# A change to a kernel

A Trainium2 kernel in raw Bass. Each change is traced through the code before it is run; then its result is given, and at the end why.

## The kernel

This version passes the check below. Parts that the changes do not touch are left out, as marked.

~~~python
from contextlib import ExitStack
import numpy as np
import concourse.bass as bass
from concourse import mybir
from concourse.bass import ds
F32 = mybir.dt.float32
BF16 = mybir.dt.bfloat16
I32 = mybir.dt.int32
ALU = mybir.AluOpType
ACT = mybir.ActivationFunctionType
AX = mybir.AxisListType
NT, P, D = 16, 128, 128
# ... lines 13 to 18 left out
NE, PS = 64, 32
E = NE * PS
EC_N = E // P
FF, R = 512, 16
FC = FF // P
LN_EPS = 1e-5
# ... lines 25 to 29 left out
def build(nc, a, out):
    ctx = ExitStack()
    with ctx:
        def sb(name, shape, dt=F32):
            return ctx.enter_context(nc.sbuf_tensor(name, shape, dt))
        def sem(name):
            return ctx.enter_context(nc.semaphore(name))
        bank = ctx.enter_context(nc.psum_tensor("bank", [P, 8, 512], F32))
        arena = sb("arena", [P, NT * E])
        X = sb("X", [P, NT, D])
        slots = sb("slots", [P, 2, E])
# ... lines 41 to 47 stand in the diff
        mean_w = sb("mean_w", [P, P])
        hmask = sb("hmask", [P, NH])
        selcol = sb("selcol", [P, NS])
        mhalf = sb("mhalf", [P, 16])
        xs = sb("xs", [P, 2, D])
        xr = sb("xr", [P, 2, D])
        xT = sb("xT", [P, 2, 256])
        lny = sb("lny", [P, 2, GT, D])
        lnst = sb("lnst", [P, 2, GT, 6])
        lnmv = sb("lnmv", [P, 2, GT, 2])
        lnve = sb("lnve", [P, 2, GT])
        lnrs = sb("lnrs", [P, 2, GT])
        wa = sb("wa", [P, 2, 4, D])
        ab = sb("ab", [P, 2, 3])
# ... lines 62 to 72 stand in the diff
            off[0] += cols
            assert off[0] <= NT * E
            return v if dt == F32 else v.bitcast(dt)
        xconv = carve(NC * NT * P).rearrange("p (c n) -> p c n", c=NC)
        sz = carve(NC * NT * P).rearrange("p (c n) -> p c n", c=NC)
        dt_all = carve(NC * NT * P).rearrange("p (c n) -> p c n", c=NC)
        dtx_all = carve(NC * NT * P).rearrange("p (c n) -> p c n", c=NC)
        dA = carve(2 * 4 * GW).rearrange("p (b n) -> p b n", b=2)
        dBx = carve(2 * 4 * GW).rearrange("p (b n) -> p b n", b=2)
        Bs = carve(NT * P // 2, BF16)
# ... lines 83 to 117 left out
        on = carve(2 * D).rearrange("p (b n) -> p b n", b=2)
        oT = carve(2 * D).rearrange("p (b n) -> p b n", b=2)
        wraw = carve(4 * D).rearrange("p (i n) -> p i n", i=4)
        top_attn = off[0]
        EC = arena[:, :].rearrange("p (t e) -> p t e", t=NT)
        xtl = slotsT[:, 0, :, :]
# ... lines 124 to 132 stand in the diff
        rd = carve(2 * NH * P).rearrange("p (b h n) -> p b h n", b=2, h=NH)
        qkT = carve(2 * 2 * D).rearrange("p (b n) -> p b n", b=2)
        vpad = carve(2 * NH * 32).rearrange("p (b h n) -> p b h n", b=2, h=NH)
# ... lines 136 to 166 left out
        hT = carve(2 * FC * GW).rearrange("p (b c n) -> p b c n", b=2, c=FC)
        ld_const, ld_x, ld_mamba, ld_attn, ld_moe = (sem(f"ld_{n}") for n in ("const", "x", "mamba", "attn", "moe"))
        ld_eb, ld_ret, ld_xa1, ld_ffn = (sem(f"ld_{n}") for n in ("eb", "ret", "xa1", "ffn"))
        ld_xs4 = [sem("ld_xs4_0"), sem("ld_xs4_1")]
        ld_ctx = [sem("ld_ctx0"), sem("ld_ctx1")]
        ld_mask = [sem("ld_mask0"), sem("ld_mask1")]
        ld_ew = [sem(f"ld_ew{i}") for i in range(4)]
        stored = sem("stored")
        set_v, set_p, set_w = sem("set_v"), sem("set_p"), sem("set_w")
        lny_s, lnst_s, lnmv_s, lnve_s, lnrs_s, x_ready = (sem(n) for n in ("ln_y", "ln_stats", "ln_mv", "ln_ve", "ln_rstd", "x_ready"))
        m_tr, m_xT, m_mm, m_silu, m_silz = (sem(f"m_{n}") for n in ("tr", "xT", "mm", "silu", "silz"))
        m_wx, m_dtin, m_bs, m_dtp, m_abs, m_ln1, m_relu, m_dt, m_dtx = (sem(f"m_{n}") for n in ("wx", "dtin", "bs", "dtp", "abs", "ln", "relu", "dt", "dtx"))
        m_dA, m_dz, m_B, m_dBx, m_h, m_sum, m_y, m_o, m_A = (sem(f"m_{n}") for n in ("dA", "dz", "B", "dBx", "h", "sum", "y", "o", "A"))
        m_e, m_split = sem("m_e"), sem("m_split")
        a_xs, a_xr, a_tr, a_xT, a_qkv, a_qk, a_v, a_kexp, a_mb, a_esc = (sem(f"a_{n}") for n in ("xs", "xr", "tr", "xT", "qkv", "qk", "v", "kexp", "mb", "esc"))
# ... lines 182 to 189 stand in the diff
        f_w, f_wp, f_wt, f_wc, f_xs, f_tr, f_xT, f_h, f_g, f_o = (sem(f"f_{n}") for n in ("w", "wp", "wt", "wc", "xs", "tr", "xT", "h", "g", "o"))
        passed_dve, passed_act, passed_pool = sem("passed_dve"), sem("passed_act"), sem("passed_pool")
        block = ctx.enter_context(nc.Block())
        def tile(buf, t, k=1):
            v = buf[:, ds(t, k), :]
            return v.rearrange("p a n -> p (a n)") if k == 1 else v
# ... lines 196 to 206 left out
        def steps(eng, step):
# ... lines 208 to 212 left out
            for t in range(NT - 4, NT + 1):
                step(t // 2, t % 2)
        def ok(t):
            return not isinstance(t, int) or 0 <= t < NT
        def bc(ap, n):
            return ap.to_broadcast([ap.shape[0], ap.shape[1], n])
        def mid(ap, n):
            return ap.unsqueeze(1).to_broadcast([ap.shape[0], n, ap.shape[1]])
        def num(x):
            return isinstance(x, int)
        @block.sync
# ... lines 224 to 229 stand in the diff
            sp.dma_start(w_in, a["L0_attn_W_in"]).then_inc(ld_mamba, 16)
            sp.dma_start(cwb.rearrange("p d k -> p (d k)"),
                         a["L0_attn_conv_w"].rearrange("d k -> (d k)").partition_broadcast(P)).then_inc(ld_mamba, 16)
            for dst, name in ((convb, "L0_attn_conv_b"), (bdt, "L0_attn_b_dt"), (Dv, "L0_attn_D")):
                sp.dma_start(dst, a[name].rearrange("(c p) -> p c", p=P), allow_slow_non_contiguous=True).then_inc(ld_mamba, 16)
# ... lines 235 to 242 left out
            sp.dma_start(X[:, :, :], xt).then_inc(ld_x, 16)
            for g in range(2, G):
                sp.wait_ge(m_tr, g - 1)
                sp.dma_start(xs4[:, g % 2, :, :], xt[:, GT * g:GT * g + GT, :]).then_inc(ld_xs4[g % 2], 16)
            for i, n in enumerate(("Wq", "Wk", "Wv", "Wo")):
                sp.dma_start(wa[:, 0, i, :], a["L0_xattn_" + n]).then_inc(ld_attn, 16)
            for lay in range(2):
                for i, n in enumerate(("bq", "bk", "bv")):
                    sp.dma_start(ab[:, lay, i:i + 1], a[f"L{lay}_xattn_{n}"].rearrange("(p o) -> p o", o=1)).then_inc(ld_attn, 16)
                sp.dma_start(abr[:, lay, :], a[f"L{lay}_xattn_bo"].partition_broadcast(P)).then_inc(ld_attn, 16)
# ... lines 253 to 256 left out
            for row in (0, 64, 96):
                sp.dma_start(slots[row:row + 1, 0, :], pb_row).then_inc(ld_moe, 16)
            def attn_loads(lay):
                def step(j, par):
                    t, u = 2 * j + par, NT * lay + 2 * j + par
# ... lines 262 to 264 left out
                    if lay == 0:
                        if not (num(t) and t < 2):
                            sp.wait_ge(a_mb, t - 1)
# ... lines 268 to 282 stand in the diff
            sp.dma_start(kvl, a["L1_attn_past_kv"].rearrange("h d e -> (h d) e")).then_inc(ld_ret, 16)
            sp.dma_start(gnw, a["L1_attn_gn_weight"].partition_broadcast(P)).then_inc(ld_ret, 16)
            sp.dma_start(gnb, a["L1_attn_gn_bias"].partition_broadcast(P)).then_inc(ld_ret, 16)
# ... lines 286 to 288 left out
            sp.dma_start(bpr, a["L1_ffn_b_proj"].partition_broadcast(P)).then_inc(ld_ffn, 16)
# ... lines 290 to 298 left out
            for g in range(G):
                sp.wait_ge(x_ready, LN_FFN + g + 1)
                sp.dma_start(ot[:, GT * g:GT * g + GT, :], X[:, GT * g:GT * g + GT, :]).then_inc(stored, 16)
            sp.wait_ge(stored, 16 * OUT_DMAS)
        @block.gpsimd
        def _(pool):
            def ln_rstd(e, par, k):
                pool.wait_ge(lnmv_s, e + 1)
                pool.sem_inc(passed_pool, 1)
                pool.tensor_scalar(lnve[:, par, 0:k], lnmv[:, par, 0:k, 1], LN_EPS, None, ALU.add).then_inc(lnve_s, 1)
                pool.wait_ge(lnve_s, e + 1)
                pool.tensor_tensor(lnrs[:, par, 0:k], lnve[:, par, 0:k], mhalf[:, 0:k], ALU.pow).then_inc(lnrs_s, 1)
            pool.memset(mhalf[:, :], -0.5)
            pool.memset(mean_w[:, :], 1.0 / P)
            pool.memset(onesb[:, :], 1.0).then_inc(set_p, 1)
# ... lines 314 to 326 left out
            def attention(lay, ln0):
                def stage(t, par):
                    u = NT * lay + t
                    if not (num(u) and u < 2):
                        pool.wait_ge(a_tr, u - 1)
                    pool.tensor_copy(xs[:, par, :], tile(X, t)).then_inc(a_xs, 1)
# ... lines 333 to 335 left out
                def step(j, par):
                    t = 2 * j + par
                    u = NT * lay + t
                    if ok(t + 3):
                        stage(t + 3, 1 - par)
                    if ok(t):
                        if not (num(t) and t < 2):
                            pool.wait_ge(lny_s, ln0 + t - 1)
                        pool.tensor_tensor(xr[:, par, :], tile(X, t), abr[:, lay, :], ALU.add).then_inc(a_xr, 1)
                    if ok(t + 2):
                        pool.wait_ge(a_qk, u + 3)
                        if not (num(u) and u < 0):
                            pool.wait_ge(a_s, 2 * u + 2)
                        pool.tensor_tensor(kexp[:, par, :, :], mid(kT[:, par, :], NH), bc(hmask[:, :].unsqueeze(2), SK),
                                           ALU.mult).then_inc(a_kexp, 1)
# ... lines 351 to 397 stand in the diff
            pool.wait_ge(x_ready, LN_RET)
            pool.wait_ge(ld_ret, 16 * 5)
            def stage(t, par):
                if not (num(t) and t < 2):
                    pool.wait_ge(r_tr, t - 1)
                pool.tensor_copy(xs[:, par, :], tile(X, t)).then_inc(r_xs, 1)
            stage(0, 0)
            def step(j, par):
                t = 2 * j + par
                if ok(t + 3):
                    stage(t + 3, 1 - par)
                if ok(t):
                    if not (num(t) and t < 2):
                        pool.wait_ge(lny_s, LN_RET + t - 1)
                    pool.tensor_tensor(xr[:, par, :].rearrange("p (h e) -> p h e", e=HD), tile(X, t).rearrange("p (h e) -> p h e", e=HD),
                                       bc(gnb.unsqueeze(2), HD), ALU.add).then_inc(r_xr, 1)
                if ok(t + 2):
# ... lines 415 to 417 left out
                    pool.tensor_tensor(qexp[:, par, :, :], mid(qkT[:, par, 0:P], NH), bc(hmask[:, :].unsqueeze(2), P),
                                       ALU.mult).then_inc(r_qe, 1)
                if ok(t - 1):
                    pool.wait_ge(r_ve, t)
                    pool.tensor_tensor(gsc[:, 1 - par, 3:4], gsc[:, 1 - par, 2:3], mhalf[:, 0:1], ALU.pow).then_inc(r_rs, 1)
# ... lines 423 to 440 left out
        def _(act):
            A = act.activation
# ... lines 443 to 490 left out
            def attention(lay, ln0):
# ... lines 492 to 505 left out
                def step(j, par):
                    t = 2 * j + par
                    u = NT * lay + t
                    if ok(t + 2):
# ... lines 510 to 512 left out
                        act.copy(xT[:, par, 0:P + SK], bank[:, 1, 0:P + SK]).then_inc(a_xT, 1)
                    if ok(t + 1):
                        probs(u + 1, 1 - par, 0)
                    if ok(t - 1):
# ... lines 517 to 519 left out
                        act.copy(oT[:, 1 - par, :], bank[:, 1, 0:D]).then_inc(a_otc, 1)
                    if ok(t + 2):
# ... lines 522 to 526 left out
                        A(kT[:, par, :], bank[:, 0, P:P + SK], ACT.Identity, bias=ab[:, lay, 1:2]).then_inc(a_qk, 1)
# ... lines 528 to 532 left out
                    if ok(t):
# ... lines 534 to 538 left out
                        act.copy(poT[:, par, :, :], bank[:, 6, :].rearrange("p (r n) -> p r n", r=4)).then_inc(a_po, 1)
                steps(act, step)
            act.wait_ge(ld_attn, 16 * 12)
            attention(0, LN_XA0)
# ... lines 543 to 576 stand in the diff
                    for b in range(2):
                        act.wait_ge(c_tr, 4 * (t + 1) + b + 1)
                        if b == 0 and not (num(t) and t < 1):
                            act.wait_ge(c_y, t)
                        act.copy(slotsT[:, 1 - par, 4 * b:4 * b + 4, :], bank[:, b, :].rearrange("p (c n) -> p c n", c=4)).then_inc(c_ca, 1)
            steps(act, step)
            act.wait_ge(x_ready, LN_RET)
            def step(j, par):
                t = 2 * j + par
                if ok(t + 2):
# ... lines 587 to 589 left out
                    act.copy(xT[:, par, 0:P], bank[:, 1, 0:P]).then_inc(r_xT, 1)
# ... lines 591 to 595 left out
                    act.copy(qkT[:, par, :], bank[:, 0, 0:2 * P]).then_inc(r_qk, 1)
                if ok(t + 1):
# ... lines 598 to 600 left out
                    act.copy(crs[:, 1 - par, :], bank[:, 0, 3 * P:4 * P]).then_inc(r_crc, 1)
                if ok(t):
# ... lines 603 to 605 left out
                    act.copy(rpo[:, par, :, :], bank[:, 6, :].rearrange("p (r n) -> p r n", r=4)).then_inc(r_po, 1)
            steps(act, step)
            act.wait_ge(set_w, 7)
            act.copy(wa[:, 1, :, :], bank[:, 0, :].rearrange("p (i n) -> p i n", i=4)).then_inc(set_w, 1)
# ... lines 610 to 614 left out
            act.copy(bT[0:R, FF:FF + D], bank[0:R, 1, 0:D]).then_inc(f_wc, 1)
            act.wait_ge(f_wt, 3)
            act.copy(w1T, bank[:, 2, :]).then_inc(f_wc, 1)
            act.wait_ge(f_wt, 4)
            act.copy(w2T, bank[:, 3, :].rearrange("p (c n) -> p c n", c=FC)).then_inc(f_wc, 1)
            def step(j, par):
# ... lines 621 to 624 left out
                act.copy(fxT[:, par, :], bank[:, 0, :]).then_inc(f_xT, 1)
                for c in range(FC):
# ... lines 627 to 629 left out
                    A(hT[:, par, c, :], bank[:, 2 + c, :], ACT.Gelu, bias=bfcr[:, c:c + 1]).then_inc(f_g, 1)
            pairs(act, G, step)
        @block.vector
        def _(dve):
            TT, TS, STT, RED = dve.tensor_tensor, dve.tensor_scalar, dve.scalar_tensor_tensor, dve.tensor_reduce
            def ln_stats(e, par, acc, res, k):
                y = lny[:, par, 0:k, :] if k > 1 else lny[:, par, 0, :]
                TT(y, acc, res, ALU.add).then_inc(lny_s, 1)
                dve.wait_ge(lny_s, e + 1)
                for i in range(k):
                    ins = dve.bn_stats(lnst[:, par, i, :], lny[:, par, i, :])
                ins.then_inc(lnst_s, 1)
                dve.wait_ge(lnst_s, e + 1)
                dve.sem_inc(passed_dve, 1)
                for i in range(k):
                    ins = dve.bn_aggr(lnmv[:, par, i, :], lnst[:, par, i, :])
                ins.then_inc(lnmv_s, 1)
            def ln_norm(e, par, t, k):
                dve.wait_ge(lnrs_s, e + 1)
                for i in range(k):
                    ins = TS(tile(X, t + i), lny[:, par, i, :], lnmv[:, par, i, 0:1], lnrs[:, par, i:i + 1], ALU.subtract, ALU.mult)
# ... lines 651 to 657 stand in the diff
            for k in range(KC):
                ins = TT(wk[:, k, :], w_in[:, 0:DI], cwb[:, :, k], ALU.mult)
            ins.then_inc(set_v, 1)
            dve.wait_ge(m_A, 1)
            TS(Am, Am, -1.0, None, ALU.mult).then_inc(m_A, 1)
            for g in range(G):
                gw = slice(GW * g, GW * g + GW)
# ... lines 665 to 668 left out
                TT(bres, bank[:, 7, :], Bs[:, gw], ALU.subtract).then_inc(m_split, 1)
# ... lines 670 to 672 left out
                TT(Bs[96:128, gw], bres[96:128, :], Bs[96:128, gw], ALU.subtract).then_inc(m_bs, 1)
# ... lines 674 to 679 left out
                TT(dt_all[:, :, gw], sp_r, sp_l, ALU.add).then_inc(m_dt, 1)
                dve.wait_ge(m_dt, g + 1)
                TT(dtx_all[:, :, gw], dt_all[:, :, gw], xconv[:, :, gw], ALU.mult).then_inc(m_dtx, 1)
            dve.wait_ge(m_dtx, G)
            def quad(g, k):
# ... lines 685 to 688 left out
                TT(dBx[:, k % 2, :].rearrange("p (s n) -> p s n", s=4), bank[:, 0:4, :],
                   mid(dtx_all[:, c, ds(GW * g, GW)], 4), ALU.mult).then_inc(m_dBx, 1)
                dve.wait_ge(m_dz, kk + 1)
                dve.wait_ge(m_dBx, kk + 1)
                dve.tensor_tensor_scan(dBx[:, k % 2, :], dA[:, k % 2, :], dBx[:, k % 2, :], 0.0, ALU.mult, ALU.add).then_inc(m_h, 1)
# ... lines 694 to 714 left out
            def attention(lay, ln0):
# ... lines 716 to 740 left out
                def step(j, par):
# ... lines 742 to 745 left out
                    if ok(t - 1):
# ... lines 747 to 752 left out
                        TT(on[:, 1 - par, :].rearrange("p (h n) -> p h n", h=NH), o[:, :, 0:HD], bc(rden[:, 1 - par, :, :], HD), ALU.mult).then_inc(a_on, 1)
# ... lines 754 to 771 left out
            dve.memset(slots[:, 0, :], 0.0).then_inc(set_w, 1)
            attention(0, LN_XA0)
            dve.wait_ge(ld_moe, 64)
            dve.tensor_copy(phib[:, :], slots[:, 0, :]).then_inc(e_pb, 1)
            dve.wait_ge(e_pb, 1)
            TT(slots[:, 1, :], slots[:, 0, :], phib[:, :], ALU.subtract).then_inc(e_pb, 1)
            dve.wait_ge(e_pb, 2)
            dve.tensor_copy(phib[64:128, :], slots[64:128, 1, :]).then_inc(e_pb, 1)
            dve.wait_ge(e_pb, 3)
            TT(phib[96:128, :], slots[96:128, 1, :], phib[96:128, :], ALU.subtract).then_inc(e_pb, 1)
# ... lines 782 to 829 stand in the diff
                    for b in range(2, 4):
                        dve.wait_ge(c_tr, 4 * (t + 1) + b + 1)
                        if b == 2 and not (num(t) and t < 1):
# ... lines 833 to 836 left out
                if ok(t):
                    dve.wait_ge(c_y, t + 1)
                    ln_stats(LN_MOE + t, par, bank[:, 4 + par, 0:D], tile(X, t), 1)
            steps(dve, step)
            dve.wait_ge(ld_ret, 16 * 5)
            STT(kvbd.rearrange("p (h e) -> p h e", e=HD), mid(kvl, NH), float(NH * HD), bc(hmask[:, :].unsqueeze(2), HD), ALU.mult, ALU.mult).then_inc(set_v, 1)
            dve.memset(vpad[:, :, :, HD:32], 0.0)
            def decayed(t, par, hf):
# ... lines 845 to 847 left out
                TT(rd[:, par, 8 * hf:8 * hf + 8, :].rearrange("p (b h) n -> p b (h n)", b=2), bank[:, 2 + 2 * hf:4 + 2 * hf, :],
                   decay[:, 8 * hf:8 * hf + 8, :].rearrange("p (b h) n -> p b (h n)", b=2), ALU.mult).then_inc(r_rd, 1)
            def step(j, par):
# ... lines 851 to 854 left out
                if ok(t - 1):
                    dve.wait_ge(r_sel, t)
                    dve.wait_ge(r_crc, t)
                    TT(gr[:, q, :], bank[:, 7, 0:D], crs[:, q, :], ALU.add).then_inc(r_r, 1)
                    dve.wait_ge(r_r, t)
                    dve.bn_stats(gst[:, q, :], gr[:, q, :]).then_inc(r_st, 1)
                    dve.wait_ge(r_st, t)
                    dve.sem_inc(passed_dve, 1)
                    dve.bn_aggr(gmv[:, q, :], gst[:, q, :]).then_inc(r_mv, 1)
# ... lines 864 to 895 left out
            RED(amx[:, 1:2], wf2, AX.X, ALU.max, apply_absolute_value=True).then_inc(f_w, 1)
            dve.wait_ge(f_w, 2)
            TS(amx[:, 4:6], amx[:, 2:4], 1.0 / QMAX, None, ALU.mult).then_inc(f_wp, 1)
# ... lines 899 to 902 left out
            for i, (w, tq) in enumerate(((wf1.rearrange("p c n -> p (c n)"), tq1), (wf2, tq2))):
                TS(tq, w, amx[:, 6 + i:7 + i], ROUND, ALU.mult, ALU.add).then_inc(f_wp, 1)
                dve.wait_ge(f_wp, n + 1)
                TS(tq, tq, ROUND, QMAX, ALU.subtract, ALU.min).then_inc(f_wp, 1)
                dve.wait_ge(f_wp, n + 2)
                TS(tq, tq, -QMAX - 1.0, amx[:, 4 + i:5 + i], ALU.max, ALU.mult).then_inc(f_wp, 1)
                dve.wait_ge(f_wp, n + 3)
                TT(tq, tq, w, ALU.subtract).then_inc(f_wp, 1)
                dve.wait_ge(f_wp, n + 4)
                TT(w, w, tq, ALU.add).then_inc(f_wp, 1)
                n += 5
            TS(afc[0:R, :], afc[0:R, :], 2.0, None, ALU.mult)
            TS(apj[0:R, :], apj[0:R, :], 2.0, None, ALU.mult).then_inc(f_wp, 1)
# ... lines 916 to 923 left out
            ln_norm(LN_FFN + G - 1, 1, GT * (G - 1), GT)
        @block.tensor
# ... lines 926 to 932 stand in the diff
                pe.wait_ge(ld_xs4[par], 16 * (g // 2 + 1))
                if g >= 1:
                    pe.wait_ge(m_xT, g)
                for j in range(GT):
                    ins = pe.transpose(bank[:, 0, P * j:P * j + P], xs4[:, par, j, :], I)
# ... lines 938 to 945 left out
                for c in range(NC):
                    if g >= 1:
                        pe.wait_ge(m_silz, 2 * (g - 1) + c + 1)
                    MM(bank[:, 3 + c, :], w_in[:, DI + P * c:DI + P * c + P], xTp[:, par, :, KC - 1:], start=True, stop=True).then_inc(m_mm, 1)
            for g in range(G):
# ... lines 951 to 960 left out
                for c in range(NC):
                    MM(bank[:, 5 + c, :], wdt[0:R, P * c:P * c + P], dtin[0:R, :], start=True, stop=True).then_inc(m_dtp, 1)
# ... lines 963 to 999 left out
            def attention(lay, ln0):
# ... lines 1001 to 1015 left out
                def step(j, par):
# ... lines 1017 to 1047 left out
                    if ok(t - 1):
                        pe.wait_ge(a_otc, u)
                        MM(bank[:, 1, 0:D], oT[:, 1 - par, :], wo, start=True, stop=True).then_inc(a_out, 1)
# ... lines 1051 to 1075 left out
            for b in range(4):
                for i in range(4):
                    ins = pe.transpose(bank[:, b, P * i:P * i + P], phir[:, 4 * b + i, :], I)
                ins.then_inc(set_w, 1)
            pe.wait_ge(e_phi, 4)
            pe.wait_ge(e_pb, 4)
            def step(j, par):
                t = 2 * j + par
# ... lines 1084 to 1118 stand in the diff
                    pe.wait_ge(c_n, t + 2)
                    for b in range(4):
                        if not (num(t) and t < 0):
                            if b < 2:
                                pe.wait_ge(c_ca, 2 * t + b + 1)
# ... lines 1124 to 1130 stand in the diff
                        pe.wait_ge(lny_s, LN_MOE + t - 1)
                    pe.wait_ge(c_ca, 2 * t + 2)
                    pe.wait_ge(c_cv, 2 * t + 2)
                    for c in range(EC_N):
                        ins = MM(bank[:, 4 + par, 0:D], slotsT[:, par, c, :], Yt[:, c, :], start=(c == 0), stop=(c == EC_N - 1))
# ... lines 1136 to 1148 left out
            def step(j, par):
                t = 2 * j + par
                if ok(t + 2):
# ... lines 1152 to 1154 left out
                    pe.transpose(bank[:, 1, 0:P], xs[:, par, :], I).then_inc(r_tr, 1)
# ... lines 1156 to 1216 left out
            def up(g, par):
# ... lines 1218 to 1224 left out
                for c in range(FC):
                    if not (num(g) and g == 0):
                        pe.wait_ge(f_g, 4 * (g - 1) + c + 1)
                    MM(bank[:, 2 + c, :], w1T[:, P * c:P * c + P], fxT[:, par, :], start=True, stop=True).then_inc(f_h, 1)
# ... lines 1229 to 1243 left out
def shape_constants():
    p = np.arange(P)
    gamma = 1.0 - 2.0 ** (-5.0 - np.arange(NH, dtype=np.float64))
    diff = p[None, :] - p[:, None]
    decay = np.where(diff[:, None, :] >= 0, gamma[None, :, None] ** np.maximum(diff, 0)[:, None, :], 0.0)
    part = p[:, None]
    return {
        "c_ident": np.eye(P, dtype=np.float32),
        "c_hmask": (part // HD == np.arange(NH)[None, :]).astype(np.float32),
# ... lines 1253 to 1258 stand in the diff
    import numpy as _np
    import concourse.bacc as _bacc
    from concourse import mybir as _mybir
# ... lines 1262 to 1268 left out
    out = nc.dram_tensor("out_0", (NT, P, D), F32, kind="ExternalOutput").ap()
# ... lines 1270 to 1272 left out
~~~

## The check

Each version is built for the chip and then run in the instruction-level simulator with its race detector on. The run must end, and the outputs must be finite and agree with the reference within bounds. A version can fail by a data race, a semaphore race, a deadlock, NaN or inf, wrong values, a read of memory that it has not written, or a refusal by the build. The simulator fills memory that was never written with NaN and refuses most reads of bytes that still belong to an earlier tile. The race detector takes semaphore waits and drains, with what follows from them, as order. Queue order serves between TensorE's matmuls and transposes, except in the row-tile case below; on another engine it does not order a compute instruction's write after an earlier compute instruction's read, whatever the distance. It also counts as data races, when nothing orders them, two engines on one PSUM bank and 32-partition quadrant, reads included; two matmuls from different row tiles of one tiling mode into one bank and quadrant; and two Pool instructions in which different Q7 cores both read or both write the same 16 partitions, the cores being counted from each operand's start partition. A wait on an engine's compute instruction covers its earlier compute instructions. Most reads of SBUF or PSUM bytes last written under another tensor's name are refused, padding included.

## Change 1, to the kernel above

~~~diff
--- before.py
+++ after.py
@@ -41,7 +41,7 @@
         slotsT = sb("slotsT", [P, 2, EC_N, P])
         phiT = sb("phiT", [P, E])
         phib = sb("phib", [P, E], BF16)
-        Yt = sb("Yt", [P, EC_N, D])
+        spare = sb("spare", [P, E])
         ident = sb("ident", [P, P])
         identb = sb("identb", [P, P], BF16)
         onesb = sb("onesb", [P, P], BF16)
@@ -62,11 +62,12 @@
         abr = sb("abr", [P, 2, D])
         sel9 = sb("sel9", [P, 4 * (HD + 1)])
         sel8 = sb("sel8", [P, 4 * HD])
+        sel4 = sb("sel4", [P, P])
         rC = sb("rC", [P, NT, PS])
         mxn = sb("mxn", [P, 2, NE])
         mxp = sb("mxp", [P, 2, PS])
         rD = sb("rD", [P, 2, NE])
-        sm = sb("sm", [P, 96])
+        sm = sb("sm", [P, 96 + 4])
         off = [0]
         def carve(cols, dt=F32):
             v = arena[:, off[0]:off[0] + cols]
@@ -124,9 +125,12 @@
         xtlT = slotsT[:, 1, :, :]
         phir = slotsT[:, 0, :, :]
         lgc = slotsT[:, :, :, :].rearrange("p b c n -> p b (c n)")
-        fold = Yt[:, 0:12, :].rearrange("p c n -> p (c n)")
-        moe_y = slots[:, 0, :].rearrange("p (c n) -> p c n", c=EC_N)
-        ew = slots[:, 1, :].rearrange("p (b e n) -> p b e n", b=4, e=4)
+        fold = spare[:, 0:E // 2]
+        Yt = phiT[:, :].rearrange("p (c n) -> p c n", c=EC_N)
+        ring = [b.rearrange("p (e n) -> p e n", e=16) for b in (slots[:, 0, :], slots[:, 1, :], spare[:, :])]
+        bve, bnm, brs, bof = (sm[:, 32 + EC_N * i:32 + EC_N * (i + 1)] for i in range(4))
+        def in_place(t):
+            return isinstance(t, int) and t < 3
         off[0] = 0
         decay = carve(NH * P).rearrange("p (h n) -> p h n", h=NH)
         qexp = carve(2 * NH * P).rearrange("p (b h n) -> p b h n", b=2, h=NH)
@@ -182,8 +186,8 @@
         a_s, a_max, a_sub, a_exp, a_pt, a_ptc, a_pv, a_po, a_sel = (sem(f"a_{n}") for n in ("s", "max", "sub", "exp", "pt", "ptc", "pv", "po", "sel"))
         a_rden, a_on, a_ot, a_otc, a_out, a_flag, a_bvo, a_bias = (sem(f"a_{n}") for n in ("rden", "on", "ot", "otc", "out", "flag", "bvo", "bias"))
         e_xs, e_tr, e_xT, e_log, e_lgc, e_mxp, e_mxn, e_subD, e_subC, e_expD, e_expC = (sem(f"e_{n}") for n in ("xs", "tr", "xT", "log", "lgc", "mxp", "mxn", "subD", "subC", "expD", "expC"))
-        e_sum, e_sumC, e_rD, e_rC, e_Dn, e_xt, e_pb, e_phi, e_fold1, e_fold2 = (sem(f"e_{n}") for n in ("sum", "sumC", "rD", "rC", "Dn", "xt", "pb", "phi", "fold1", "fold2"))
-        y_clip, y_mv, y_ve, y_n, y_tanh, y_tr, y_trc, y_mm, y_out = (sem(f"y_{n}") for n in ("clip", "mv", "ve", "n", "tanh", "tr", "trc", "mm", "out"))
+        e_sum, e_sumC, e_rD, e_rC, e_Dn, e_xt, e_pb, e_phi, e_fold, e_sum32 = (sem(f"e_{n}") for n in ("sum", "sumC", "rD", "rC", "Dn", "xt", "pb", "phi", "fold", "sum32"))
+        y_xt, y_clip, y_mv, y_ve, y_tanh, y_tr, y_trc, y_mm, y_out = (sem(f"y_{n}") for n in ("xt", "clip", "mv", "ve", "tanh", "tr", "trc", "mm", "out"))
         c_n, c_tr, c_ca, c_cv, c_y = (sem(f"c_{n}") for n in ("n", "tr", "ca", "cv", "y"))
         r_xs, r_xr, r_tr, r_xT, r_qkv, r_cr, r_qk, r_crc, r_v, r_qe, r_s, r_rd, r_pv, r_po, r_sel = (sem(f"r_{n}") for n in ("xs", "xr", "tr", "xT", "qkv", "cr", "qk", "crc", "v", "qe", "s", "rd", "pv", "po", "sel"))
         r_r, r_st, r_mv, r_m1, r_d, r_v2, r_m2, r_ve, r_rs, r_t1, r_t2 = (sem(f"r_{n}") for n in ("r", "st", "mv", "m1", "d", "v2", "m2", "ve", "rs", "t1", "t2"))
@@ -224,6 +228,7 @@
         def _(sp):
             for dst, name in ((ident, "c_ident"), (hmask, "c_hmask"), (selcol, "c_selcol"), (sel9, "c_sel9"), (sel8, "c_sel8")):
                 sp.dma_start(dst[:, :], a[name]).then_inc(ld_const, 16)
+            sp.dma_start(sel4[0:4, :], a["c_sel4"]).then_inc(ld_const, 16)
             xt = a["x"].rearrange("t p d -> p t d")
             sp.dma_start(xs4[:, 0, :, :], xt[:, 0:GT, :]).then_inc(ld_xs4[0], 16)
             sp.dma_start(xs4[:, 1, :, :], xt[:, GT:2 * GT, :]).then_inc(ld_xs4[1], 16)
@@ -268,15 +273,14 @@
                         sp.dma_start(maskb[:, par, :], tile(a["mask_Bx1xSxS2_ik1"].rearrange("t o q k -> q t (o k)"), t)).then_inc(ld_mask[par], 16)
                 pairs(sp, NT, step)
             attn_loads(0)
-            sp.wait_ge(e_xt, NT)
-            ebv = a["L0_ffn_expert_b"].rearrange("(c n) h -> n c h", n=4)
-            for n in range(4):
-                sp.dma_start(moe_y[32 * n:32 * n + 32, :, :], ebv[n].partition_broadcast(PS)).then_inc(ld_eb, 16)
-            ewv = a["L0_ffn_expert_w"].rearrange("(c n) d h -> c d n h", n=4)
-            for c in range(EC_N):
-                if c >= 4:
-                    sp.wait_ge(y_mm, c - 3)
-                sp.dma_start(ew[:, c % 4, :, :], ewv[c]).then_inc(ld_ew[c % 4], 16)
+            sp.wait_ge(e_log, 4 * NT)
+            sp.dma_start(phiT[0:4, :].rearrange("p (c h) -> p c h", c=EC_N), a["L0_ffn_expert_b"].rearrange("(c n) h -> n c h", n=4)).then_inc(ld_eb, 16)
+            sp.wait_ge(y_xt, 4)
+            ewv = a["L0_ffn_expert_w"].rearrange("(b n) d h -> b d n h", b=4)
+            for b in range(4):
+                if b >= len(ring):
+                    sp.wait_ge(y_mm, b - len(ring) + 1)
+                sp.dma_start(ring[b % len(ring)], ewv[b]).then_inc(ld_ew[b], 16)
             sp.wait_ge(x_ready, LN_RET)
             sp.dma_start(decay, a["c_decay"]).then_inc(ld_ret, 16)
             sp.dma_start(wqkv, a["L1_attn_W_qkv"]).then_inc(ld_ret, 16)
@@ -351,47 +355,47 @@
                     if ok(t - 1):
                         ln_rstd(ln0 + t - 1, 1 - par, 1)
                 steps(pool, step)
-            pool.wait_ge(ld_const, 80)
+            pool.wait_ge(ld_const, 96)
             attention(0, LN_XA0)
             pool.wait_ge(x_ready, LN_MOE)
-            def moe_stage(t, par):
-                if not (num(t) and t < 2):
-                    pool.wait_ge(e_tr, t - 1)
-                pool.tensor_copy(xs[:, par, :], tile(X, t)).then_inc(e_xs, 1)
-            moe_stage(0, 0)
             def step(j, par):
                 t = 2 * j + par
-                if ok(t + 3):
-                    moe_stage(t + 3, 1 - par)
+                if ok(t + 1):
+                    pool.wait_ge(e_mxp, t + 2)
+                    pool.tensor_tensor(tile(EC, t + 1).rearrange("p (n s) -> p n s", s=PS), lgc[:, 1 - par, :].rearrange("p (n s) -> p n s", s=PS),
+                                       mid(mxp[:, 1 - par, :], NE), ALU.subtract).then_inc(e_subC, 1)
                 if ok(t):
-                    pool.wait_ge(e_expC, t + 1)
-                    if not (num(t) and t == 0):
-                        pool.wait_ge(e_sumC, t)
-                    c = tile(EC, t)
-                    pool.tensor_tensor(fold[:, 0:E // 2], c[:, 0:E // 2], c[:, E // 2:E], ALU.add).then_inc(e_fold1, 1)
-                    pool.wait_ge(e_fold1, t + 1)
-                    pool.tensor_tensor(fold[:, E // 2:3 * E // 4], fold[:, 0:E // 4], fold[:, E // 4:E // 2], ALU.add).then_inc(e_fold2, 1)
                     pool.wait_ge(e_rD, t + 1)
                     v = slots[:, par, :].rearrange("p (n s) -> p n s", s=PS)
                     pool.tensor_tensor(v, v, bc(rD[:, par, :].unsqueeze(2), PS), ALU.mult).then_inc(e_Dn, 1)
                 if ok(t + 1):
-                    pool.wait_ge(e_mxp, t + 2)
-                    pool.tensor_tensor(tile(EC, t + 1).rearrange("p (n s) -> p n s", s=PS), lgc[:, 1 - par, :].rearrange("p (n s) -> p n s", s=PS),
-                                       mid(mxp[:, 1 - par, :], NE), ALU.subtract).then_inc(e_subC, 1)
+                    pool.wait_ge(e_expC, t + 2)
+                    if not (num(t) and t < 0):
+                        pool.wait_ge(e_sum32, t + 1)
+                    c = tile(EC, t + 1)
+                    pool.tensor_tensor(fold, c[:, 0:E // 2], c[:, E // 2:E], ALU.add).then_inc(e_fold, 1)
             steps(pool, step)
-            pool.wait_ge(y_mv, 2)
-            pool.tensor_scalar(sm[:, 64:80], sm[:, 32:64].rearrange("p (c n) -> p c n", n=2)[:, :, 1], LN_EPS, None, ALU.add).then_inc(y_ve, 1)
-            pool.wait_ge(y_ve, 1)
-            pool.tensor_tensor(sm[:, 80:96], sm[:, 64:80], mhalf[:, :], ALU.pow).then_inc(y_ve, 1)
-            pool.wait_ge(y_out, 1)
+            for b in range(4):
+                mv = sm[:, 8 * b:8 * b + 8].rearrange("p (c n) -> p c n", n=2)
+                k = slice(4 * b, 4 * b + 4)
+                pool.wait_ge(y_mv, 2 * b + 2)
+                pool.tensor_scalar(bve[:, k], mv[:, :, 1], LN_EPS, None, ALU.add)
+                pool.tensor_scalar(bnm[:, k], mv[:, :, 0], -1.0, None, ALU.mult).then_inc(y_ve, 1)
+                pool.wait_ge(y_ve, 3 * b + 1)
+                pool.tensor_tensor(brs[:, k], bve[:, k], mhalf[:, 0:4], ALU.pow).then_inc(y_ve, 1)
+                pool.wait_ge(y_ve, 3 * b + 2)
+                pool.tensor_tensor(bof[:, k], bnm[:, k], brs[:, k], ALU.mult).then_inc(y_ve, 1)
+            pool.wait_ge(e_rC, NT)
             def step(j, par):
                 t = 2 * j + par
                 if ok(t + 2):
-                    if not (num(t) and t < 0):
+                    if num(t) and t == 1:
+                        pool.wait_ge(y_mm, 4)
+                    if not (num(t) and t < 2):
                         pool.wait_ge(c_tr, 4 * t + 4)
-                    pool.tensor_tensor(slots[:, par, :].rearrange("p (n s) -> p n s", s=PS),
-                                       tile(EC, t + 2).rearrange("p (n s) -> p n s", s=PS),
-                                       mid(tile(rC, t + 2), NE), ALU.mult).then_inc(c_n, 1)
+                    v = tile(EC, t + 2).rearrange("p (n s) -> p n s", s=PS)
+                    dst = v if in_place(t + 2) else slots[:, par, :].rearrange("p (n s) -> p n s", s=PS)
+                    pool.tensor_tensor(dst, v, mid(tile(rC, t + 2), NE), ALU.mult).then_inc(c_n, 1)
                 if ok(t):
                     ln_rstd(LN_MOE + t, par, 1)
             steps(pool, step)
@@ -543,34 +547,46 @@
             for b in range(4):
                 act.wait_ge(set_w, 3 + b)
                 act.copy(phiT[:, 512 * b:512 * b + 512], bank[:, b, :]).then_inc(e_phi, 1)
+            def stage(t, par):
+                if not (num(t) and t < 2):
+                    act.wait_ge(e_tr, t - 1)
+                    act.sem_inc(passed_act, 1)
+                act.copy(xs[:, par, :], tile(X, t)).then_inc(e_xs, 1)
+            stage(0, 0)
             def step(j, par):
                 t = 2 * j + par
                 if ok(t + 2):
                     act.wait_ge(e_tr, t + 3)
                     if not (num(t) and t < 0):
                         act.wait_ge(e_log, 4 * t + 4)
-                    act.copy(xT[:, par, 0:P], bank[:, 0, 0:P]).then_inc(e_xT, 1)
-                if ok(t + 1):
-                    act.wait_ge(e_subD, t + 2)
-                    A(slots[:, 1 - par, :], slots[:, 1 - par, :], ACT.Exp).then_inc(e_expD, 1)
-                if ok(t + 2):
+                    act.copy(xT[:, par, 0:P], bank[:, 2, 0:P]).then_inc(e_xT, 1)
                     if not (num(t) and t < 0):
                         act.wait_ge(e_subD, t + 1)
                         act.wait_ge(e_subC, t + 1)
                     for b in range(4):
                         act.wait_ge(e_log, 4 * (t + 2) + b + 1)
-                        act.copy(lgc[:, par, 512 * b:512 * b + 512], bank[:, b, :]).then_inc(e_lgc, 1)
+                        act.copy(lgc[:, par, 512 * b:512 * b + 512], bank[:, b % 2, :]).then_inc(e_lgc, 1)
                 if ok(t + 1):
                     act.wait_ge(e_subC, t + 2)
                     act.sem_inc(passed_act, 1)
                     A(tile(EC, t + 1), tile(EC, t + 1), ACT.Exp).then_inc(e_expC, 1)
+                    act.wait_ge(e_subD, t + 2)
+                    A(slots[:, 1 - par, :], slots[:, 1 - par, :], ACT.Exp).then_inc(e_expD, 1)
+                if ok(t + 3):
+                    stage(t + 3, 1 - par)
             steps(act, step)
-            act.wait_ge(y_n, 1)
-            A(xtl, xtl, ACT.Tanh).then_inc(y_tanh, 1)
-            for b in range(4):
+            def xtl_T(b):
                 act.wait_ge(y_tr, b + 1)
                 act.copy(xtlT[:, 4 * b:4 * b + 4, :], bank[:, b, :].rearrange("p (c n) -> p c n", c=4)).then_inc(y_trc, 1)
-            act.wait_ge(y_out, 1)
+            for b in range(4):
+                act.wait_ge(y_ve, 3 * b + 3)
+                for c in range(4 * b, 4 * b + 4):
+                    ins = A(xtl[:, c, :], xtl[:, c, :], ACT.Tanh, bias=bof[:, c:c + 1], scale=brs[:, c:c + 1])
+                ins.then_inc(y_tanh, 1)
+                if b > 0:
+                    xtl_T(b - 1)
+            xtl_T(3)
+            act.wait_ge(y_out, 4)
             def step(j, par):
                 t = 2 * j + par
                 if ok(t + 1):
@@ -651,7 +667,7 @@
                 ins.then_inc(x_ready, 1)
             dve.memset(wx, 0.0).then_inc(set_w, 1)
             dve.memset(xTp[:, :, :, 0:KC - 1], 0.0)
-            dve.wait_ge(ld_const, 80)
+            dve.wait_ge(ld_const, 96)
             dve.tensor_copy(identb[:, :], ident[:, :])
             dve.tensor_copy(sel, bc(selcol[:, :].unsqueeze(2), P))
             dve.wait_ge(ld_mamba, 16 * 12)
@@ -782,48 +798,46 @@
             dve.wait_ge(e_pb, 4)
             def step(j, par):
                 t = 2 * j + par
+                lg = lgc[:, 1 - par, :].rearrange("p (n s) -> p n s", s=PS)
+                if ok(t + 1):
+                    dve.wait_ge(e_lgc, 4 * (t + 1) + 4)
+                    if not (num(t) and t < 1):
+                        dve.wait_ge(e_rC, t)
+                    RED(mxp[:, 1 - par, :], lg.rearrange("p n s -> p s n"), AX.X, ALU.max).then_inc(e_mxp, 1)
                 if ok(t):
                     dve.wait_ge(e_expD, t + 1)
                     RED(mxn[:, par, :], slots[:, par, :].rearrange("p (n s) -> p n s", s=PS), AX.X, ALU.add).then_inc(e_sum, 1)
                     dve.wait_ge(e_sum, t + 1)
                     dve.reciprocal(rD[:, par, :], mxn[:, par, :]).then_inc(e_rD, 1)
                 if ok(t + 1):
-                    lg = lgc[:, 1 - par, :].rearrange("p (n s) -> p n s", s=PS)
-                    dve.wait_ge(e_lgc, 4 * (t + 1) + 4)
                     if not (num(t) and t < 1):
-                        dve.wait_ge(e_rC, t)
                         dve.wait_ge(e_rD, t)
-                    RED(mxp[:, 1 - par, :], lg.rearrange("p n s -> p s n"), AX.X, ALU.max).then_inc(e_mxp, 1)
                     RED(mxn[:, 1 - par, :], lg, AX.X, ALU.max).then_inc(e_mxn, 1)
                     dve.wait_ge(e_mxn, t + 2)
                     if not (num(t) and t < 1):
                         dve.wait_ge(e_xt, t)
                     TT(slots[:, 1 - par, :].rearrange("p (n s) -> p n s", s=PS), lg, bc(mxn[:, 1 - par, :].unsqueeze(2), PS), ALU.subtract).then_inc(e_subD, 1)
                 if ok(t):
-                    dve.wait_ge(e_fold2, t + 1)
-                    RED(mxp[:, par, :], fold[:, E // 2:3 * E // 4].rearrange("p (n s) -> p s n", s=PS), AX.X, ALU.add).then_inc(e_sumC, 1)
+                    dve.wait_ge(e_sum32, t + 1)
+                    RED(mxp[:, par, :], bank[:, 3, :].rearrange("p (n s) -> p s n", s=PS), AX.X, ALU.add).then_inc(e_sumC, 1)
                     dve.wait_ge(e_sumC, t + 1)
                     dve.reciprocal(tile(rC, t), mxp[:, par, :]).then_inc(e_rC, 1)
             steps(dve, step)
-            dve.wait_ge(e_xt, NT)
-            TS(xtl, bank[:, 4:8, :].rearrange("p b (c n) -> p (b c) n", n=D), -33000.0, 65000.0, ALU.max, ALU.min).then_inc(y_clip, 1)
-            dve.wait_ge(y_clip, 1)
             bst = lny[:, :, :, :].rearrange("p b j n -> p (b j n)")[:, 0:EC_N * 6].rearrange("p (c n) -> p c n", n=6)
-            bmv = sm[:, 32:64].rearrange("p (c n) -> p c n", n=2)
-            for c in range(EC_N):
-                ins = dve.bn_stats(bst[:, c, :], xtl[:, c, :])
-            ins.then_inc(y_mv, 1)
-            dve.wait_ge(y_mv, 1)
-            for c in range(EC_N):
-                ins = dve.bn_aggr(bmv[:, c, :], bst[:, c, :])
-            ins.then_inc(y_mv, 1)
-            dve.wait_ge(y_ve, 2)
-            for c in range(EC_N):
-                ins = TS(xtl[:, c, :], xtl[:, c, :], bmv[:, c, 0:1], sm[:, 80 + c:81 + c], ALU.subtract, ALU.mult)
-            ins.then_inc(y_n, 1)
-            dve.wait_ge(y_mm, EC_N)
-            dve.wait_ge(ld_eb, 64)
-            TT(Yt[:, :, :], bank[:, 4:8, :].rearrange("p b (c n) -> p (b c) n", n=D), moe_y, ALU.add).then_inc(y_out, 1)
+            for b in range(4):
+                dve.wait_ge(y_xt, b + 1)
+                TS(xtl[:, 4 * b:4 * b + 4, :], bank[:, 4 + b, :].rearrange("p (c n) -> p c n", n=D), -33000.0, 65000.0, ALU.max, ALU.min).then_inc(y_clip, 1)
+                dve.wait_ge(y_clip, b + 1)
+                for c in range(4 * b, 4 * b + 4):
+                    ins = dve.bn_stats(bst[:, c, :], xtl[:, c, :])
+                ins.then_inc(y_mv, 1)
+                dve.wait_ge(y_mv, 2 * b + 1)
+                for c in range(4 * b, 4 * b + 4):
+                    ins = dve.bn_aggr(sm[:, 2 * c:2 * c + 2], bst[:, c, :])
+                ins.then_inc(y_mv, 1)
+            for b in range(4):
+                dve.wait_ge(y_mm, b + 1)
+                dve.tensor_copy(Yt[:, 4 * b:4 * b + 4, :], bank[:, 4 + b, :].rearrange("p (c n) -> p c n", n=D)).then_inc(y_out, 1)
             def step(j, par):
                 t = 2 * j + par
                 if ok(t + 1):
@@ -926,7 +940,7 @@
         def _(pe):
             MM = pe.matmul
             I = ident[:, :]
-            pe.wait_ge(ld_const, 80)
+            pe.wait_ge(ld_const, 96)
             pe.wait_ge(set_v, 1)
             for g in range(G):
                 par = g % 2
@@ -1084,35 +1098,53 @@
                 if ok(t + 2):
                     pe.wait_ge(e_xs, t + 3)
                     if not (num(t) and t < -1):
-                        pe.wait_ge(e_lgc, 4 * (t + 1) + 1)
-                    pe.transpose(bank[:, 0, 0:P], xs[:, par, :], I).then_inc(e_tr, 1)
+                        pe.wait_ge(e_xT, t + 2)
+                    pe.transpose(bank[:, 2, 0:P], xs[:, par, :], I).then_inc(e_tr, 1)
                 if ok(t - 1):
                     pe.wait_ge(e_Dn, t)
                     for c in range(EC_N):
                         ins = MM(bank[:, 4 + c // 4, P * (c % 4):P * (c % 4) + P], slots[:, 1 - par, P * c:P * c + P], tile(X, t - 1),
                                  start=(num(t) and t == 1 and c % 4 == 0), stop=(num(t) and t == NT), skip_group_check=True)
-                    ins.then_inc(e_xt, 1)
+                        if num(t) and t == NT and c % 4 == 3:
+                            ins.then_inc(y_xt, 1)
+                    if not (num(t) and t == NT):
+                        ins.then_inc(e_xt, 1)
                 if ok(t + 2):
                     pe.wait_ge(e_xT, t + 3)
                     for b in range(4):
-                        if b > 0 and not (num(t) and t < -1):
-                            pe.wait_ge(e_lgc, 4 * (t + 1) + b + 1)
-                        MM(bank[:, b, :], xT[:, par, 0:P], phiT[:, 512 * b:512 * b + 512], start=True, stop=False)
-                        MM(bank[:, b, :], onesb[:, :], phib[:, 512 * b:512 * b + 512], start=False, stop=True).then_inc(e_log, 1)
+                        if b > 1 or not (num(t) and t < -1):
+                            pe.wait_ge(e_lgc, 4 * (t + 2) + b - 1)
+                        MM(bank[:, b % 2, :], xT[:, par, 0:P], phiT[:, 512 * b:512 * b + 512], start=True, stop=False)
+                        MM(bank[:, b % 2, :], onesb[:, :], phib[:, 512 * b:512 * b + 512], start=False, stop=True).then_inc(e_log, 1)
+                if ok(t):
+                    pe.wait_ge(e_fold, t + 1)
+                    if not (num(t) and t < 1):
+                        pe.wait_ge(e_sumC, t)
+                    MM(bank[:, 3, :], I, fold[:, 0:512], start=True, stop=False)
+                    MM(bank[:, 3, :], I, fold[:, 512:1024], start=False, stop=True).then_inc(e_sum32, 1)
             steps(pe, step)
-            pe.wait_ge(y_tanh, 1)
+            pe.wait_ge(ld_eb, 16)
             for b in range(4):
+                pe.wait_ge(y_clip, b + 1)
+                MM(bank[:, 4 + b, :], sel4[0:4, :], phiT[0:4, 512 * b:512 * b + 512], start=True, stop=False, skip_group_check=True)
+            pe.wait_ge(e_rC, NT)
+            def experts(b):
+                pe.wait_ge(y_trc, b + 1)
+                pe.wait_ge(ld_ew[b], 16)
+                for c in range(4 * b, 4 * b + 4):
+                    for n in range(4):
+                        ins = MM(bank[32 * n:32 * n + 32, 4 + b, P * (c % 4):P * (c % 4) + P], xtlT[:, c, 32 * n:32 * n + 32],
+                                 ring[b % len(ring)][:, 4 * (c % 4) + n, :], start=False, stop=True, skip_group_check=True)
+                ins.then_inc(y_mm, 1)
+            for b in range(4):
+                pe.wait_ge(y_tanh, b + 1)
                 for i in range(4):
                     ins = pe.transpose(bank[:, b, P * i:P * i + P], xtl[:, 4 * b + i, :], I)
                 ins.then_inc(y_tr, 1)
-            pe.wait_ge(y_trc, 4)
-            for c in range(EC_N):
-                pe.wait_ge(ld_ew[c % 4], 16 * (c // 4 + 1))
-                for n in range(4):
-                    ins = MM(bank[32 * n:32 * n + 32, 4 + c // 4, P * (c % 4):P * (c % 4) + P], xtlT[:, c, 32 * n:32 * n + 32], ew[:, c % 4, n, :],
-                             start=True, stop=True, skip_group_check=True)
-                ins.then_inc(y_mm, 1)
-            pe.wait_ge(y_out, 1)
+                if b > 0:
+                    experts(b - 1)
+            experts(3)
+            pe.wait_ge(y_out, 4)
             def step(j, par):
                 t = 2 * j + par
                 if ok(t + 1):
@@ -1124,7 +1156,8 @@
                             else:
                                 pe.wait_ge(c_cv, 2 * t + b - 2 + 1)
                         for i in range(4):
-                            ins = pe.transpose(bank[:, b, P * i:P * i + P], slots[:, 1 - par, P * (4 * b + i):P * (4 * b + i) + P], I)
+                            src = EC[:, t + 1, :] if in_place(t + 1) else slots[:, 1 - par, :]
+                            ins = pe.transpose(bank[:, b, P * i:P * i + P], src[:, P * (4 * b + i):P * (4 * b + i) + P], I)
                         ins.then_inc(c_tr, 1)
                 if ok(t):
                     if not (num(t) and t < 2):
@@ -1253,6 +1286,7 @@
         "c_selcol": ((part >= 32) & (part % 32 == np.arange(NS)[None, :])).astype(np.float32),
         "c_sel9": ((p % 32 < HD + 1)[:, None] & ((HD + 1) * (p // 32) + p % 32)[:, None].__eq__(np.arange(4 * (HD + 1))[None, :])).astype(np.float32),
         "c_sel8": ((p % 32 < HD)[:, None] & (HD * (p // 32) + p % 32)[:, None].__eq__(np.arange(4 * HD)[None, :])).astype(np.float32),
+        "c_sel4": (np.arange(P)[None, :] // PS == np.arange(4)[:, None]).astype(np.float32),
         "c_decay": decay.astype(np.float32),
     }
 def kernel(**inputs):
~~~

### Trace

1. Hunks in order.
- `Yt` buffer becomes `spare` [P, 2048], same bytes.
- New `sel4` [P, P]; `sm` grows by 4 columns.
- `fold` = `spare[:, 0:1024]`; `Yt` aliases `phiT`; `ring` = `slots[0]`, `slots[1]`, `spare`; `bve, bnm, brs, bof` in `sm[32:96]`.
- Semaphores: `e_fold`, `e_sum32`, `y_xt` in; `e_fold1`, `e_fold2`, `y_n` out.
- `sel4` load; `ld_const` waits become 96.
- SP: bias into `phiT[0:4]`; four weight loads into `ring`.
- Pool: staging removed, routing step reordered, per-block statistics, in-place scaling for tiles 0 to 2.
- ACT: takes staging; xT from bank 2; logits banks b % 2; Tanh with scale and bias.
- DVE: reordered, column sum from bank 3, per-block clip, stats and `Yt` copy.
- PE: banks 2, 0/1, 3; bias seed matmul; `experts(b)`; in-place transpose source.
- Constant `c_sel4`.

2. `ld_const`: six DMAs, 6 x 16 = 96, matching all three printed waits. SBUF grows by 528 B per partition; the sum is skipped. The input declarations are left out.

3. Start of the routing loop on ACT. `stage(0, 0)` executes `act.copy(xs[:, 0, :], tile(X, 0))` with no wait of its own. Pool had `pool.wait_ge(x_ready, LN_MOE)` before its staging; ACT gets no such line. ACT's preceding waits are `act.wait_ge(set_w, 3 + b)`, raised by PE's transposes of `phir`.

X tile 0 is written by DVE `ln_norm` in attention. Does ACT already know it? ACT's last attention waits come from PE work on tiles 14 and 15 (`a_otc`, `a_po` copies). That work rests on DVE's `a_on` for those tiles, issued many steps after `ln_norm` of tile 0, and a wait on an engine's compute instruction covers its earlier compute instructions. Tile 0 is closed.

Tile 1 at t = -2 has no wait in `stage`, and is closed the same way.

4. Later tiles. `stage(t+3)` for tile 15 runs at t = 12, after ACT waited `e_subD >= t + 2` from DVE's routing loop, which follows all of DVE's attention norms. That holds from t = -1 (tile 2) on. The `xs` slots were last read by PE attention transposes, which precede `set_w`. Reuse: tile k waits `e_tr >= k - 1`, the transpose of tile k - 2. Closed by those waits.

5. Banks 0 and 1. Logit block n = 4(t+2)+b waits `e_lgc >= n - 1`, so the copy of block n - 2 (same bank) is done. At t = -2, b = 0 and 1 skip; `pe.wait_ge(e_phi, 4)` covers ACT's earlier reads. At t = -1, b = 0: n = 4, wait 3, copy 2 done. Bank 2: transpose of tile t+2 waits `e_xT >= t + 2`. Bank 3: PE waits `e_sumC >= t`; DVE waits `e_sum32 >= t + 1`. Each pair is ordered.

6. Cycle check, trip t = 0.
- PE(-1): transpose 1, logits 1, whose blocks n = 6, 7 need `e_lgc` 5, 6 from ACT(-1), which copies them at once.
- ACT(-1) then waits `e_subC >= 1`: Pool(-1) needs `e_mxp >= 1`: DVE(-1) needs `e_lgc >= 4`. Met.
- PE(0): transpose 2 needs `e_xs >= 3` from the end of ACT(-1). Logits 2, b = 2 needs `e_lgc >= 9` from ACT(0), which needs `e_subD >= 1`, `e_subC >= 1`. Met.
- Fold matmul 0 needs `e_fold >= 1` from Pool(-1), after `e_expC >= 1`. Met.
- ACT(0) `e_subC >= 2`: DVE(0) `e_mxp` 2 needs `e_lgc >= 8`, given in ACT(-1).
- DVE(t) waits `e_xt >= t`: PE(t) issues tile t-1 first, after `e_Dn >= t` from Pool(t-1). The highest wait is 14; `e_xt` reaches 15.
- DVE(t) `e_sum32 >= t+1` needs PE(t) past logits t+2, needing ACT(t), which needs only `e_subD >= t + 1`. No cycle.

7. Buffer reuse in the loop.
- `mxp[:, par]` overwritten by the sum of tile t; Pool's reader `e_subC` of tile t precedes `e_fold`, then `e_sum32`. The max of t+1 waits `e_rC >= t`.
- `fold` rewrite waits `e_sum32 >= t + 1`.
- `lgc[:, par]` rewrite waits `e_subD`, `e_subC >= t + 1`, covering both reductions of tile t.
- `rD[:, par]` rewrite at t+2: DVE(t+1) waited `e_xt >= t + 1`, which follows `e_Dn` of t.
- `mxn[:, par]` sum follows `e_expD`, after `e_subD`.
- Sum value: 1024 folded columns, two identity matmuls give 512 = 16 x 32, reduced over n. All 64 experts are counted.

8. After the loop.
- Bias DMA waits `e_log >= 64`, after the last `phiT` read.
- Ring loads wait `y_xt >= 4`, the last matmul reading `slots`. `spare`'s last reader, fold matmul 15, is issued in PE(15), before PE(16); matmuls complete in order.
- Clip of block b writes `slotsT[:, 0]` = `lgc[:, 0]` (tile 14): DVE(14) waited `e_sum32 >= 15`, which follows Pool's `e_subC` of 14. `xtlT` = `lgc[:, 1]`: ACT waited `e_subC`, `e_subD >= 16`.
- DVE reads bank 4+b after `y_xt >= b + 1` while PE's accumulation writes later banks only, and the seed of bank 4+b waits `y_clip >= b + 1`.
- Load b = 3 into `slots[0]` waits `y_mm >= 1`.
- Transposes into banks 2, 3 follow `e_rC >= NT` and ACT's `y_tanh`.

9. Seed and experts. `sel4[0:4].T @ phiT[0:4, 512b:]` gives partition p the bias of expert 4c + p // 32, as `moe_y` did. The seed writes all 512 columns of the bank on all 128 partitions, and that write sets all bits of the bank, so the experts add. Weights: `ring[...][:, 4*(c%4)+n]` is expert 16b + 4(c%4) + n = 4c + n. Is the K = 4 seed a different row tile? Both operands start at partition 0, as do the experts'; row tile 0 in both. `Yt` copy b overwrites `phiT` after `y_mm >= b + 1`, later than all four seeds, and under the name `phiT`.

10. Pool statistics. `y_ve` counts 3b+1, 3b+2, 3b+3; ACT waits 3b+3. The `bve` write is covered by the following increment. Slices per b are disjoint. Tanh((x - mean) x rstd) = Tanh(x x brs + bof). All operands start at partition 0.

11. Combine loop. Tiles 0 to 2 scale in place after `e_rC >= NT`, which follows the fold reads. Tile 3 (t = 1) writes `slots[1]` after `y_mm >= 4`; tile 4 writes `slots[0]` later, waiting `c_tr >= 12`; tile 5 waits `c_tr >= 16`, tile 3's transposes. `in_place` needs integer t; the head of `steps` is left out, and the `num(t) and t == 1` test of the accumulation shows t = 1 as an integer, so Pool's tile 2 (t = 0) and PE's tile 2 (t = 1) agree. DVE lost its `y_out`-era waits but copies `Yt` itself; its `slotsT` writes follow `c_tr`, after `y_out >= 4`. `bst` in `lny` is reread only by DVE before `y_mv`.

12. Weighing. No printed line yields a race, cycle or wrong count. The riskiest new access is ACT's unguarded `stage(0, 0)` and `stage(1, 1)`, ordered through DVE's `a_on` increments of late attention tiles; second is the seed followed by `start=False` experts, which rests on the written bits. The forecast is a pass.

Verdict before the run: it passes the check (chance of passing: 66 in 100).

### Result

The version passed the check.

## Why change 1 passed

A near version failed with a semaphore race:

~~~text
SemaphoreRace: PE (I-5667) waits for semaphore $115 ld_ew0 >= 16, which can be met by SP (I-132) (incremented it to 16) and also by SP (I-141) (incremented it to 64): on hardware the wait may pass after either.
~~~

From that version to this one (the hunks that bear on the fault; 2 others are left out):

~~~diff
--- before.py
+++ after.py
@@ -128,11 +128,8 @@
         fold = spare[:, 0:E // 2]
         Yt = phiT[:, :].rearrange("p (c n) -> p c n", c=EC_N)
-        ring = [b.rearrange("p (k e n) -> p k e n", k=4, e=4) for b in (slots[:, 0, :], slots[:, 1, :], spare[:, :])]
-        RING = 4 * len(ring)
+        ring = [b.rearrange("p (e n) -> p e n", e=16) for b in (slots[:, 0, :], slots[:, 1, :], spare[:, :])]
         bve, bnm, brs, bof = (sm[:, 32 + EC_N * i:32 + EC_N * (i + 1)] for i in range(4))
         def in_place(t):
             return isinstance(t, int) and t < 3
-        def ew(c):
-            return ring[c % RING // 4][:, c % 4, :, :]
         off[0] = 0
         decay = carve(NH * P).rearrange("p (h n) -> p h n", h=NH)
@@ -178,5 +175,5 @@
         ld_ctx = [sem("ld_ctx0"), sem("ld_ctx1")]
         ld_mask = [sem("ld_mask0"), sem("ld_mask1")]
-        ld_ew = [sem(f"ld_ew{i}") for i in range(3)]
+        ld_ew = [sem(f"ld_ew{i}") for i in range(4)]
         stored = sem("stored")
         set_v, set_p, set_w = sem("set_v"), sem("set_p"), sem("set_w")
@@ -280,9 +277,9 @@
             sp.dma_start(phiT[0:4, :].rearrange("p (c h) -> p c h", c=EC_N), a["L0_ffn_expert_b"].rearrange("(c n) h -> n c h", n=4)).then_inc(ld_eb, 16)
             sp.wait_ge(y_xt, 4)
-            ewv = a["L0_ffn_expert_w"].rearrange("(c n) d h -> c d n h", n=4)
-            for c in range(EC_N):
-                if c >= RING:
-                    sp.wait_ge(y_mm, c - RING + 1)
-                sp.dma_start(ew(c), ewv[c]).then_inc(ld_ew[c % 3], 16)
+            ewv = a["L0_ffn_expert_w"].rearrange("(b n) d h -> b d n h", b=4)
+            for b in range(4):
+                if b >= len(ring):
+                    sp.wait_ge(y_mm, b - len(ring) + 1)
+                sp.dma_start(ring[b % len(ring)], ewv[b]).then_inc(ld_ew[b], 16)
             sp.wait_ge(x_ready, LN_RET)
             sp.dma_start(decay, a["c_decay"]).then_inc(ld_ret, 16)
@@ -1134,10 +1131,10 @@
             def experts(b):
                 pe.wait_ge(y_trc, b + 1)
+                pe.wait_ge(ld_ew[b], 16)
                 for c in range(4 * b, 4 * b + 4):
-                    pe.wait_ge(ld_ew[c % 3], 16 * (c // 3 + 1))
                     for n in range(4):
-                        ins = MM(bank[32 * n:32 * n + 32, 4 + b, P * (c % 4):P * (c % 4) + P], xtlT[:, c, 32 * n:32 * n + 32], ew(c)[:, n, :],
-                                 start=False, stop=True, skip_group_check=True)
-                    ins.then_inc(y_mm, 1)
+                        ins = MM(bank[32 * n:32 * n + 32, 4 + b, P * (c % 4):P * (c % 4) + P], xtlT[:, c, 32 * n:32 * n + 32],
+                                 ring[b % len(ring)][:, 4 * (c % 4) + n, :], start=False, stop=True, skip_group_check=True)
+                ins.then_inc(y_mm, 1)
             for b in range(4):
                 pe.wait_ge(y_tanh, b + 1)
~~~

The version holds most narrowly at the expert-weight loads. The rule stands in the message and in the Trainium skill, "DMA: Bandwidth & Descriptors": a DMA's 16 increments arrive engine by engine, so two DMAs in flight on one semaphore can fill a count of 16 before the first has landed.

In the near version `then_inc(ld_ew[c % 3], 16)` had a wait only for `c >= RING`, with `RING` = 4 x 3 = 12. Loads c = 0, 3, 6, 9 went out on `ld_ew0` with no wait between them, 4 x 16 = 64, while PE waited `16 * (c // 3 + 1)` = 16 for c = 0. I-132 is likely c = 0 and I-141 likely c = 9. On a chip the matmuls could read weights still landing (not run).

Here `sp.dma_start(ring[b % len(ring)], ewv[b]).then_inc(ld_ew[b], 16)` gives each of four semaphores one DMA, so `pe.wait_ge(ld_ew[b], 16)` means that load is complete. Load b = 3 reuses `slots[:, 0, :]` only after `y_mm >= 1`, raised by the last matmul of `experts(0)`. The original kernel shared `ld_ew[c % 4]`, protected by `sp.wait_ge(y_mm, c - 3)`, which kept one load in flight per semaphore.

The trace in hindsight. Steps 5 to 11 carried the forecast, but no step tested `ld_ew`: step 8 ordered the `ring` buffers and never counted one DMA per semaphore, where the near version failed.

Step 6 is false in "ACT(t), which needs only `e_subD >= t + 1`": before its logit copies ACT(t) also waits `e_tr >= t + 3`, `e_log >= 4t + 4` and `e_subC >= t + 1`. Each copy also waits `e_log >= 4(t + 2) + b + 1`. Step 6 is loose in "PE(t) issues tile t-1 first" as well: for t up to 13 the transpose of tile t + 2 comes before it, with waits `e_xs >= t + 3` and `e_xT >= t + 2` on ACT(t - 1). All are met, so no cycle follows.

Step 3 overstates in tying the `a_po` copy to `a_on` of the same tile: the `poT` copy of tile t stands in step t, and `on` of that tile is written one step later, so only the `a_otc` copy can carry that link. Step 3 rested on left-out attention waits, step 11 on the left-out head of `steps`. In the simulator the result settles both, and the seed followed by `start=False` experts.

To carry over. When a change deepens a ring of DMA loads or alters the index of their semaphores, list the DMAs that can be in flight on each semaphore at once; a wait for 16 means "landed" only if no other can be in flight together with the one it counts.
